# A change to a kernel

A Trainium2 kernel in raw Bass. Each change is traced through the code before it is run; then its result is given, and at the end why.

## The inputs

From the reference program:

~~~python
kernel_name = 'mk_vit_tower_cls_d1_tok_img512_r4_8c1fb7'
~~~

The reference program's inputs, by name, type and shape:

~~~text
x: float32 [32, 1, 128, 128]
cls_tok: float32 [1, 1, 128]
L0_tok_W1_w: float32 [128, 256]
L0_tok_W1_b: float32 [128]
L0_tok_W1_sw: float32 [128, 256]
L0_tok_W1_sb: float32 [128]
L0_tok_W2_w: float32 [128, 256]
L0_tok_W2_b: float32 [128]
L0_tok_W2_sw: float32 [128, 256]
L0_tok_W2_sb: float32 [128]
L0_tok_W3_w: float32 [128, 128]
L0_tok_W3_b: float32 [128]
L0_tok_eps_in1: float32 [256]
L0_tok_eps_out1: float32 [128]
L0_tok_eps_in2: float32 [256]
L0_tok_eps_out2: float32 [128]
L0_attn_Wq: float32 [128, 128]
L0_attn_bq: float32 [128]
L0_attn_Wk: float32 [128, 128]
L0_attn_bk: float32 [128]
L0_attn_Wv: float32 [128, 128]
L0_attn_bv: float32 [128]
L0_attn_Wo: float32 [128, 128]
L0_attn_bo: float32 [128]
L0_attn_rel_k: float32 [137, 16]
L0_attn_rel_v: float32 [137, 16]
L0_ffn_Wr: float32 [8, 128]
L0_ffn_br: float32 [8]
L0_ffn_W1: float32 [8, 128, 256]
L0_ffn_b1: float32 [8, 256]
L0_ffn_W2: float32 [8, 256, 128]
L0_ffn_b2: float32 [8, 128]
~~~

## The kernel

This version passes the check below. Parts that the changes do not touch are left out, as marked.

~~~python
from contextlib import ExitStack
import numpy as np
import concourse.bass as bass
from concourse import mybir
ALU = mybir.AluOpType
ACT = mybir.ActivationFunctionType
AX_X = mybir.AxisListType.X
F32 = mybir.dt.float32
F32R = mybir.dt.float32r
P = 128
IMG = 32
NPATCH = 64
PAIRS = IMG // 2
TOK = IMG * NPATCH
C = 128
PIX = 256
H, HD = 8, 16
# ... lines 18 to 20 left out
E = 8
FH = 256
BLK = 512
NBLK = TOK // BLK
# ... lines 25 to 29 left out
NT = PAIRS + 1
FB = ALL // 5
K_ID, K_PE, K_E8, K_VM, K_E8T = 0, 128, 256, 384, 512
K_PM, K_HP, K_KP, K_PR, K_PRIO = 640, 644, 646, 648, 664
K_ALL = 672
# ... lines 35 to 43 left out
def constants():
# ... lines 45 to 48 left out
    pos = np.arange(NPATCH, dtype=np.float32)[:, None]
    div = np.exp(np.arange(0, C, 2, dtype=np.float32) * np.float32(-np.log(10000.0) / C))
    ang = pos * div
    pe = np.stack([np.sin(ang), np.cos(ang)], axis=-1).reshape(NPATCH, C)
    k[:, K_PE:K_PE + C] = np.concatenate([pe, pe], axis=0)
    k[:, K_E8:K_E8 + P] = p // HD == c % H
    k[:, K_VM:K_VM + P] = p % 2 == (c // HD) % 2
    k[:, K_E8T:K_E8T + P] = p % H == c // HD
    k[:, K_PM:K_PM + 2] = (p // 32) % 2 == np.arange(2)
    k[:, K_HP:K_HP + 2] = (p // HD) % 2 == np.arange(2)
    k[:, K_KP:K_KP + 2] = p // NPATCH == np.arange(2)
    k[:, K_PR:K_PR + PAIRS] = p // H == np.arange(PAIRS)
    k[:, K_PRIO:K_PRIO + E] = E - np.arange(E)[None, :]
    return k
def vit_kernel(nc, consts, x, cls_tok, W1_w, W1_b, W1_sw, W1_sb, W2_w, W2_b, W2_sw, W2_sb, W3_w, W3_b,
               eps_in1, eps_out1, eps_in2, eps_out2, Wq, bq, Wk, bk, Wv, bv, Wo, bo, rel_k, rel_v,
               Wr, br, fW1, fb1, fW2, fb2, out):
    with ExitStack() as ctx:
        def sb(name, cols, parts=P):
            return ctx.enter_context(nc.sbuf_tensor(name, [parts, cols], F32))
        def sem(name):
            return ctx.enter_context(nc.semaphore(name))
        banks = ctx.enter_context(nc.psum_tensor("banks", [P, 8 * 512], F32))
        bank = [banks[:, 512 * i:512 * (i + 1)] for i in range(8)]
        kc = sb("kc", K_ALL)
        ident = kc[:, K_ID:K_ID + P]
        region_c = sb("region_c", PJ * IMG * QC)
        PT = region_c[:, :].rearrange("p (j b q) -> p j b q", j=PJ, b=IMG)
        gate = region_c[:, 2 * TOK:3 * TOK]
        region_d = sb("region_d", 2 * 2 * ALL)
        QP = region_d[:, 0:2 * TOK].rearrange("p (j b q) -> p j b q", j=2, b=IMG)
        QPf = region_d[:, 0:2 * TOK].rearrange("p (j t) -> p j t", j=2)
        HB = region_d[:, :].rearrange("p (u s t) -> p u s t", u=2, s=2)
        pc_rep = region_d[:, 2 * TOK + 64:2 * TOK + 576].rearrange("p (u h d) -> p u h d", u=4, h=H)
# ... lines 83 to 88 left out
        QT = sb("QT", ALL)
        xn2T = QT
        KT = sb("KT", NT * P)
        acc = KT[:, :].rearrange("p (t c) -> p t c", t=NT)
# ... lines 93 to 100 left out
        OTq = OT[:, :].rearrange("p (q b) -> p q b", b=IMG)
        OTc = sb("OTc", IMG)
        vbd = sb("vbd", IMG * C)
        VBD = vbd[:, :].rearrange("p (b c) -> p b c", b=IMG)
# ... lines 105 to 110 left out
        W3T = misc[:, M_W3:M_W3 + C]
        WrT = misc[:, M_WR:M_WR + E]
        relkT = misc[:, M_RK:M_RK + 129]
        relvT = misc[:, M_RV:M_RV + 65]
        xcT = misc[:, M_XC:M_XC + 1]
# ... lines 116 to 123 stand in the diff
        wq, wk, wv, wo = (wqkvo[:, i * C:(i + 1) * C] for i in range(4))
        rows = sb("rows", P)
        vecs = sb("vecs", NVEC)
        rel_rows = sb("rel_rows", 3 * C)
        wr = sb("wr", C)
        posb = sb("posb", C)
        bob = sb("bob", C)
        brb = sb("brb", E)
        b2s = sb("b2s", C)
        clsr = sb("clsr", C)
# ... lines 134 to 136 left out
        stats = sb("stats", NT * 6)
        mv = sb("mv", NT * 2)
        ve = sb("ve", NT)
        rstd = sb("rstd", NT)
        nmr = sb("nmr", NT)
        mhalf = sb("mhalf", 4)
        clsv = sb("clsv", 8)
        kcq = sb("kcq", NPATCH)
        vcq = sb("vcq", NPATCH)
        Sc = sb("Sc", PAIRS * H)
        cx = sb("cx", 2 * QC)
        p0d = sb("p0d", 4 * NPATCH)
        sml = sb("sml", 16)
        p0x = sb("p0x", IMG)
        ptt = sb("ptt", NPATCH)
        top = sb("top", 2 * H)
        ntop = sb("ntop", 2 * H)
        esum = sb("esum", 2 * H)
        rsum = sb("rsum", 2 * H)
        nSc = sb("nSc", PAIRS * H)
        PcA = sb("PcA", PAIRS * H)
        lg = sb("lg", NT * E)
        rt = sb("rt", 4 * NT * E)
        rs_ = sb("rs_", 2 * NT)
        combT = vbd[:, 0:5 * P]
        combP = vbd[:, 5 * P:10 * P]
        comb = combP.rearrange("p (t e) -> p t e", e=32)
        early = ExitStack()
        region_a = early.enter_context(nc.sbuf_tensor("region_a", [P, 8192], F32))
        xraw = region_a[:, 0:4096].rearrange("p (s n) -> p s n", s=2)
        xperm = region_a[:, 4096:8192]
        A2 = region_a[:, :].rearrange("p (j b q) -> p j b q", j=PJ, b=IMG)
        region_b = early.enter_context(nc.sbuf_tensor("region_b", [P, 4096], F32))
        xT = region_b[:, :].rearrange("p (r t) -> p r t", r=2)
        KM = region_b[:, :].rearrange("p (t s) -> p t s", s=2)
        early.close()
        w1_sb = sb("w1_sb", E * FH)
        w2_all = sb("w2_all", E * 2 * C)
        w2_sb = w2_all[:, :].rearrange("p (e s d) -> p e s d", e=E, s=2)
        w1_hi, w1_lo, x_hi, x_lo = (ctx.enter_context(nc.sbuf_tensor(n, [P, w], F32R)) for n, w in (
            ("w1_hi", E * FH), ("w1_lo", E * FH), ("x_hi", ALL), ("x_lo", ALL)))
        names = """d_const d_rows d_bias d_w1 d_w2 d_x0 d_x1 d_x2 d_small d_rel d_rvd d_attn d_ffn d_fw1 d_out w1hi_ok w1_split
        xlo_ok xloD_ok xhi_ok vec_ps vecs_ok eo_act ei_act wn_ok wnT_ps wnT_okA wnT_ok cls_n misc_ps misc_ok nb_ok d_w0
        d_cls d_w3 xperm_ok xT_ps xT_evA xT_evD g_ps gate_ok  in_ps xi_ok y_ps h0_ok ve_ok
        rstd_ok xn_ok xnT_ps xnT_ok vz_ok q_ps k_ps v_ps QT_ok KT_ok QP_ok KM_ok VBD_ok cls_ps clsv_ok a2_ps
# ... lines 182 to 188 stand in the diff
            n = [0]
            def link(ins):
                n[0] += 1
# ... lines 192 to 197 stand in the diff
            return i - 3 if i < 12 else 0 if i < 14 else i - 5 if i < 18 else i - 3
        def out_expert(e, g):
            return 5 + 5 * e + g
        def out_bank(u):
            return 4 + u % 4
# ... lines 203 to 205 left out
        relk8 = rel_k.unsqueeze(1)
        relv8 = rel_v.unsqueeze(1)
        @block.sync
        def _(sp_):
            xv = x.rearrange("(s b) o (i r) w -> s (b o i) (r w)", s=2, i=8)
            for half in range(2):
                sp_.dma_start(xraw[:, 0, half * 1024:(half + 1) * 1024],
                              xv[0, :, half * 1024:(half + 1) * 1024]).then_inc(S[f"d_x{half}"], 16)
            for r, b in ((V_EO1, eps_out1), (V_EO2, eps_out2), (V_B1, W1_b), (V_SB1, W1_sb), (V_B2, W2_b),
                         (V_SB2, W2_sb)):
                sp_.dma_start(rows[r:r + 1, :], b.unsqueeze(0)).then_inc(S["d_rows"], 16)
            for i, w in enumerate((W2_w, W2_sw)):
                sp_.dma_start(wprep[:, 2 + i, :], w).then_inc(S["d_w2"], 16)
            sp_.dma_start(xraw[:, 1, :], xv[1]).then_inc(S["d_x2"], 16)
            for i, w in enumerate((Wq, Wk, Wv, Wo)):
                sp_.dma_start(wqkvo[:, i * C:(i + 1) * C], w).then_inc(S["d_attn"], 16)
            for par in range(2):
                src = bass.AP(tensor=rel_v.tensor, offset=rel_v.offset + 5 * HD, ap=[[HD, NPATCH], [1, QC * HD]])
                sp_.dma_start(region_d[NPATCH * par:NPATCH * par + NPATCH, 3072:3072 + QC * HD], src).then_inc(S["d_rvd"], 16)
# ... lines 225 to 233 stand in the diff
            sp_.dma_start(w1_sb[:, :].rearrange("p (e h) -> p e h", e=E), fW1.rearrange("e d h -> d e h"))\
                .then_inc(S["d_fw1"], 16)
            sp_.dma_start(w2_sb, fW2.rearrange("e (s h) d -> h e s d", s=2)).then_inc(S["d_ffn"], 16)
            for g in range(5):
                sp_.wait_ge(S["acc_ok"], 5 + 5 * (E - 1) + g + 1)
                if g < 4:
                    for f in range(4):
                        sp_.dma_start(oq[f][:, 4 * g:4 * g + 4, :],
                                      acc[32 * f:32 * f + 32, 4 * g:4 * g + 4, :]).then_inc(S["d_out"], 16)
                else:
                    sp_.dma_start(out[:, 0, :], acc[0:IMG, PAIRS, :]).then_inc(S["d_out"], 16)
            sp_.wait_ge(S["d_out"], 16 * 17)
        @block.gpsimd
        def _(pool):
# ... lines 248 to 250 left out
            for r, b in ((V_BQ, bq), (V_BK, bk), (V_BV, bv)):
                g.dma_start(rows[r:r + 1, :], b.unsqueeze(0)).then_inc(S["d_bias"], 16)
            g.dma_start(clsr[0:IMG, :], cls_tok.rearrange("a b c -> (a b) c").to_broadcast([IMG, C]))\
                .then_inc(S["d_cls"], 16)
            g.dma_start(w3[:, :], W3_w).then_inc(S["d_w3"], 16)
            g.dma_start(rel_rows[:, 0:C].rearrange("p (h d) -> p h d", h=H),
                        relk8[4:132].to_broadcast([P, H, HD])).then_inc(S["d_rel"], 16)
            g.dma_start(rel_rows[0:1, C:2 * C].rearrange("p (h d) -> p h d", h=H),
                        relk8[132:133].to_broadcast([1, H, HD])).then_inc(S["d_rel"], 16)
            g.dma_start(rel_rows[0:65, 2 * C:3 * C].rearrange("p (h d) -> p h d", h=H),
                        relv8[4:69].to_broadcast([65, H, HD])).then_inc(S["d_rel"], 16)
            g.dma_start(wr[0:E, :], Wr).then_inc(S["d_rel"], 16)
            g.dma_start(posb[:, :], W3_b.unsqueeze(0).to_broadcast([P, C])).then_inc(S["d_small"], 16)
            g.dma_start(bob[:, :], bo.unsqueeze(0).to_broadcast([P, C])).then_inc(S["d_small"], 16)
            g.dma_start(brb[:, :], br.unsqueeze(0).to_broadcast([P, E])).then_inc(S["d_small"], 16)
            for c in range(4):
                g.dma_start(b2s[32 * c:32 * c + E, :], fb2).then_inc(S["d_small"], 16)
# ... lines 268 to 271 left out
            bb = [P, BLK // NPATCH, NPATCH]
# ... lines 273 to 276 left out
            def class_key(n):
                b = slice(n * BLK, (n + 1) * BLK)
                if n == 0:
# ... lines 280 to 283 left out
                    g.memset(q0w, 0.0).then_inc(S["q0z_ok"], 1)
                pool.wait_ge(S["QT_ok"], n + 1)
                g.tensor_tensor(tc_[:, b].rearrange("p (b q) -> p b q", q=NPATCH),
                                QT[:, b].rearrange("p (b q) -> p b q", q=NPATCH),
                                kcq[:, :].unsqueeze(1).to_broadcast(bb), ALU.mult).then_inc(S["tc_ok"], 1)
            for n in range(NBLK):
                deviation(n)
            for n in range(NBLK):
                class_key(n)
            pool.wait_ge(S["d_small"], 112)
            for n in range(NBLK):
# ... lines 295 to 300 stand in the diff
                if p >= 4:
                    pool.wait_ge(S["pc_ok"], p - 3)
                g.tensor_tensor(SP[p % 4][:, 512:520], ntop[:, o], nSc[:, p * H:(p + 1) * H], ALU.subtract)\
                    .then_inc(S["dc_ok"], 1)
            def normalised(p):
# ... lines 306 to 309 left out
                rv = r_[:, 0:2 * js].rearrange("p (j s) -> p j s", j=js).unsqueeze(3).to_broadcast([P, js, 2, NPATCH])
                g.tensor_tensor(ev, ev, rv, ALU.mult).then_inc(S["pn_ok"], 1)
                g.tensor_tensor(PcA[:, p * H:(p + 1) * H], e_[:, 512:520], r_, ALU.mult).then_inc(S["pc_ok"], 1)
            def repeat(u):
# ... lines 314 to 316 left out
                g.tensor_copy(pc_rep[:, 2 * (u % 2):2 * (u % 2) + 2, :, :].rearrange("p r h d -> p (r h) d"),
                              PcA[:, 16 * u:16 * u + 16].unsqueeze(2).to_broadcast([P, 16, HD]))\
                    .then_inc(S["rep_ok"], 1)
            for p in range(PAIRS + 2):
                if p < PAIRS:
                    difference(p)
                if p >= 2:
                    normalised(p - 2)
                    if p % 2 == 1:
# ... lines 326 to 336 stand in the diff
                pool.wait_ge(S["ve2_ok"], n + 1)
                g.tensor_tensor(rstd[0:m, t], ve[0:m, t], mhalf[0:m, 0:w], ALU.pow).then_inc(S["rstd2_ok"], 1)
                pool.wait_ge(S["rstd2_ok"], n + 1)
                pool.wait_ge(S["nm_ok"], n + 1)
# ... lines 341 to 354 stand in the diff
            link = chain(act, "act_c")
            a.dma_start(kc[:, :], consts).then_inc(S["d_const"], 16)
            for i, v in enumerate((eps_in1, eps_in2)):
                a.dma_start(ei[:, i * PIX:(i + 1) * PIX], v.unsqueeze(0).to_broadcast([P, PIX]))\
                    .then_inc(S["d_w1"], 16)
            def evac_xT(t):
# ... lines 361 to 363 left out
                a.activation(dst, bank[t % 2][:, :].rearrange("p (j m) -> p m j", j=4), ACT.Copy)\
                    .then_inc(S["xT_evA"], 1)
            def mish(n):
                b = slice(n * BLK, (n + 1) * BLK)
# ... lines 368 to 371 left out
            def root_sign(i):
                b = slice(i * PIX, (i + 1) * PIX)
# ... lines 374 to 377 left out
            for i, w in enumerate((W1_w, W1_sw)):
# ... lines 379 to 389 left out
            a.activation(wnT[:, 0:256], bank[3][:, 0:256], ACT.Copy).then_inc(S["wnT_okA"], 1)
# ... lines 391 to 397 left out
            a.activation(misc[:, :], bank[2][:, 128:128 + M_ALL], ACT.Copy).then_inc(S["misc_ok"], 1)
            mish(3)
            def evac_xn(n):
                b = slice(n * BLK, (n + 1) * BLK)
                act.wait_ge(S["xnT_ps"], n + 1)
                a.activation(xnT[:, b], bank[2 + n % 2][:, :], ACT.Copy).then_inc(S["xnT_ok"], 1)
            def evac_qk(n):
                b = slice(n * BLK, (n + 1) * BLK)
# ... lines 406 to 409 left out
                a.activation(KT[:, b], bank[7][:, :], ACT.Identity, bias=vecs[:, V_BK:V_BK + 1])\
                    .then_inc(S["KT_ok"], 1)
            def evac_v(n):
# ... lines 413 to 415 left out
                for b2 in range(2):
                    for s in range(2):
                        last = a.activation(
                            VBD[NPATCH * s:NPATCH * (s + 1), 8 * n + b2:8 * n + 8:2, :]
                            .rearrange("p r (j s d) -> p r j s d", s=2, d=HD)[:, :, :, s],
                            bank[n % 2][NPATCH * b2:NPATCH * (b2 + 1), :]
                            .rearrange("p (r j s d) -> p r j s d", r=4, s=2, d=HD)[:, :, :, s], ACT.Copy)
                last.then_inc(S["VBD_ok"], 1)
            for n in range(NBLK):
# ... lines 425 to 430 left out
            act.wait_ge(S["clsv_ok"], 1)
            for i in range(8):
                act.wait_ge(S["a2_ps"], i + 1)
                a.activation(A2[:, 0:2, :, 8 * i:8 * i + 8].rearrange("p j b q -> p (j b) q"),
                             bank[a2_bank(i, 0)].rearrange("p (q m) -> p m q", q=8), ACT.Copy)\
# ... lines 436 to 444 stand in the diff
                    a.activation(cx[:, :], cx[:, :], ACT.Exp, scale=SCALE).then_inc(S["cexp_ok"], 1)
                p = i - 1
                act.wait_ge(S["top_ok"], p + 1)
                if p >= 4:
                    act.wait_ge(S["pt_ps"], p - 3)
# ... lines 450 to 455 left out
                for h in range(H):
                    last = a.activation(dst[:, h // 2, h % 2], src[:, h // 2, h % 2], ACT.Exp, scale=SCALE,
# ... lines 458 to 463 left out
            a.activation(w1_hi[:, :], w1_sb[:, :], ACT.Copy).then_inc(S["w1hi_ok"], 1)
            def evac_x2(n):
                m = BLK if n < NBLK else IMG
                act.wait_ge(S["x2T_ps"], n + 1)
# ... lines 468 to 474 stand in the diff
                v = V_FB1 + 2 * e + s
                a.activation(HB[:, e % 2, s, blk * FB:(blk + 1) * FB], bank[h_bank(i)][:, 0:FB], ACT.Gelu,
                             bias=vecs[:, v:v + 1]).then_inc(S["gelu_ok"], 1)
            def norm2(n):
                act.wait_ge(S["nmr_ok"], n + 1)
                if n >= 2:
                    act.wait_ge(S["x2T_ps"], n - 1)
                m = P if n < NBLK else IMG
                for i in range(TPB if n < NBLK else 1):
                    t = n * TPB + i
                    last = a.activation(ST[n % 2][0:m, i * C:(i + 1) * C], KT[0:m, t * C:(t + 1) * C], ACT.Identity,
# ... lines 486 to 510 stand in the diff
            a.activation(combT[0:IMG, 4 * P:4 * P + IMG], bank[6][0:IMG, 0:IMG], ACT.Copy).then_inc(S["cT_ok"], 1)
            for i in range(18, 10 * E):
                gelu(i)
        @block.vector
        def _(dve):
            v = nc.vector
            link = chain(dve, "dve_c")
            def mark(ins):
                marks[0] += 1
                ins.then_inc(S["dve_m"], 1)
                return marks[0]
            def after(n):
                dve.wait_ge(S["dve_m"], n)
# ... lines 524 to 544 left out
            for w in range(2):
# ... lines 546 to 553 left out
                v.tensor_tensor(wn[:, w, :], wn[:, w, :], wprep[:, 2 * w, :], ALU.add).then_inc(S["wn_ok"], 1)
            link(v.tensor_tensor(nb[:, 2:4], vecs[:, V_SB1:V_SB2 + 1:3], eo[:, 6:8], ALU.mult))
            v.tensor_tensor(nb[:, 0:2], nb[:, 2:4], vecs[:, V_B1:V_B2 + 1:3], ALU.add).then_inc(S["nb_ok"], 1)
# ... lines 557 to 559 left out
            link(v.bn_stats(stats[0:1, 0:6], clsr[0:1, :]))
            link(v.bn_aggr(mv[0:1, 0:2], stats[0:1, 0:6]))
            v.tensor_scalar(clsn[0:1, 1:2], mv[0:1, 1:2], EPS, None, ALU.add).then_inc(S["ve_c"], 1)
            evac_xT(5)
            dve.wait_ge(S["wnT_ps"], 2)
            v.tensor_copy(wnT[:, 256:512], bank[3][:, 256:512]).then_inc(S["wnT_ok"], 1)
            dve.wait_ge(S["rstd_c"], 1)
            link(v.tensor_copy(sml[0:1, 0:1], clsn[0:1, 2:3]))
            v.tensor_scalar(clsn[0:1, :], clsr[0:1, :], mv[0:1, 0:1], sml[0:1, 0:1], ALU.subtract, ALU.mult)\
# ... lines 569 to 571 left out
            for s in range(2):
                v.tensor_scalar(RV[:, :, s, :], rvd, kc[:, K_KP + s:K_KP + s + 1], None, ALU.mult)
            dve.wait_ge(S["d_small"], 112)
            link(v.tensor_tensor(posb[:, :], posb[:, :], kc[:, K_PE:K_PE + C], ALU.add))
            def inner(n):
                b = slice(n * BLK, (n + 1) * BLK)
                dve.wait_ge(S["in_ps"], n + 1)
                dve.wait_ge(S["gate_ok"], n + 1)
                v.scalar_tensor_tensor(xi[:, b], bank[IN_BANKS[n]][:, :], nb[:, 1:2], gate[:, b], op0=ALU.add,
                                       op1=ALU.mult).then_inc(S["xi_ok"], 1)
            def embed(n):
                b = slice(n * BLK, (n + 1) * BLK)
                dve.wait_ge(S["y_ps"], n + 1)
                v.tensor_tensor(h0[:, b].rearrange("p (t c) -> p t c", c=C),
                                bank[Y_BANKS[n]][:, :].rearrange("p (t c) -> p t c", c=C),
                                posb[:, :].unsqueeze(1).to_broadcast([P, TPB, C]), ALU.add)\
# ... lines 588 to 590 left out
            def moments(src, n, w, m, done):
# ... lines 592 to 598 left out
                if done == "ve2_ok":
                    v.tensor_scalar(nmr[0:m, n * TPB:n * TPB + w], both[:, :, 0], -1.0, None, ALU.mult)\
                        .then_inc(S["nm_ok"], 1)
                v.tensor_scalar(ve[0:m, n * TPB:n * TPB + w], both[:, :, 1],
                                EPS, None, ALU.add).then_inc(S[done], 1)
# ... lines 604 to 628 left out
            for s in range(2):
                v.tensor_scalar(RKB[:, :, s], relkT, kc[:, K_HP + s:K_HP + s + 1], None, ALU.mult)\
                    .then_inc(S["relkb_ok"], 1)
# ... lines 632 to 636 left out
            v.tensor_tensor(clsv[:, 5:6], clsv[:, 2:3], relvT[:, 64:65], ALU.add).then_inc(S["clsv_ok"], 1)
# ... lines 638 to 659 left out
            def red(g):
                dve.wait_ge(S["tcT_ps"], g + 1)
                v.tensor_reduce(Sc[:, g * 32:g * 32 + 32], bank[4 + g][:, :].rearrange("p (m d) -> p m d", d=HD), axis=AX_X,
                                op=ALU.add).then_inc(S["tc_red"], 1)
# ... lines 664 to 670 left out
            def add(p):
# ... lines 672 to 677 left out
                v.tensor_tensor(ST[p % 2].rearrange("p (g j m) -> p g j m", g=2, j=2),
                                banks[:, 0:1024].rearrange("p (g h j m) -> p g h j m", g=2, h=2, j=2)[:, :, 0],
                                A2[:, :, 2 * p:2 * p + 2, :].rearrange("p (g j) b q -> p g j (b q)", g=2), ALU.add)\
                    .then_inc(S["st_ok"], 1)
            def softmax(p, r, new, u):
                if r is not None:
                    q = slice(8 * (r % 2), 8 * (r % 2) + 8)
                    dve.wait_ge(S["e_ok"], r + 1)
                    total = mark(v.tensor_tensor(esum[:, q], esum[:, q], SP[r % 4][:, 512:520], ALU.add))
                if p is not None:
                    o = slice(8 * (p % 2), 8 * (p % 2) + 8)
# ... lines 689 to 692 left out
                if p is not None:
# ... lines 694 to 697 left out
                    v.scalar_tensor_tensor(ntop[:, o], top[:, o], -SCALE, nSc[:, p * H:(p + 1) * H], op0=ALU.mult,
# ... lines 699 to 708 left out
                if new is not None:
                    add(new)
            def probs(p):
                dve.wait_ge(S["pt_ps"], p + 1)
                v.tensor_copy(PT[:, :, 2 * p:2 * p + 2, 0:NPATCH],
# ... lines 714 to 716 left out
            def class_scores():
# ... lines 718 to 722 left out
                v.tensor_tensor(cv[:, :, 0:NPATCH], cps, m2.unsqueeze(2).to_broadcast([P, 2, NPATCH]), ALU.subtract)
                v.tensor_scalar(cv[:, :, NPATCH], m2, -1.0, c00, ALU.mult, ALU.add).then_inc(S["cx_ok"], 1)
            def class_probs():
                dve.wait_ge(S["cexp_ok"], 1)
                link(v.tensor_reduce(r2, cv, axis=AX_X, op=ALU.add))
                link(v.reciprocal(sml[:, 8:10], r2))
                v.tensor_tensor(p0d[:, :].rearrange("p (b s k) -> p b s k", b=2, s=2),
                                cv[:, :, 0:NPATCH].unsqueeze(2).to_broadcast([P, 2, 2, NPATCH]),
                                sml[:, 8:10].unsqueeze(2).unsqueeze(3).to_broadcast([P, 2, 2, NPATCH]), ALU.mult)
                link(v.tensor_tensor(sml[:, 10:12], cv[:, :, NPATCH], sml[:, 8:10], ALU.mult))
                v.tensor_tensor(p0x[:, :].rearrange("p (r b) -> p r b", b=2),
                                kc[:, K_PR:K_PR + PAIRS].unsqueeze(2).to_broadcast([P, PAIRS, 2]),
                                sml[:, 10:12].unsqueeze(1).to_broadcast([P, PAIRS, 2]), ALU.mult)\
                    .then_inc(S["p0d_ok"], 1)
            def class_turned():
                dve.wait_ge(S["p0T_ps"], 1)
                for b2 in range(2):
                    pv = bank[6][:, b2 * P:(b2 + 1) * P].rearrange("p (r j s) -> p r j s", r=PAIRS, j=PJ)
                    tv = ptt[:, :].rearrange("p (r j) -> p r j", j=PJ)
                    link(v.tensor_scalar(tv, pv[:, :, :, 1], kc[:, K_KP + 1:K_KP + 2], None, ALU.mult))
                    last = v.scalar_tensor_tensor(PT[:, :, b2:IMG:2, NPATCH].rearrange("p j r -> p r j"),
                                                  pv[:, :, :, 0], kc[:, K_KP:K_KP + 1], tv, op0=ALU.mult,
                                                  op1=ALU.add)
# ... lines 746 to 748 left out
            add(0)
            red(3)
            dve.wait_ge(S["tc_red"], 4)
            link(v.tensor_scalar(nSc[:, :], Sc[:, :], -SCALE, None, ALU.mult))
            def outputs(u):
                dve.wait_ge(S["w1_ps"], u + 1)
                o = bank[6 + u % 2][:, 0:4 * QC].rearrange("p (b q) -> p b q", b=4)
                dve.wait_ge(S["pcx_ok"], u + 1)
                v.scalar_tensor_tensor(OTq[:, :, 4 * u:4 * u + 4].rearrange("p q b -> p b q"), o[:, :, 0:NPATCH],
                                       vecs[:, V_BV:V_BV + 1], own(u), op0=ALU.add, op1=ALU.add)
                v.tensor_copy(OTc[:, 4 * u:4 * u + 4], o[:, :, NPATCH]).then_inc(S["w1_ev"], 1)
# ... lines 760 to 765 stand in the diff
                v.tensor_tensor(own(u), bank[u % 2][:, 256:512].rearrange("p (b q) -> p b q", q=NPATCH),
                                vcq[:, :].unsqueeze(1).to_broadcast([P, 4, NPATCH]), ALU.mult)\
                    .then_inc(S["pcx_ok"], 1)
            for p in range(PAIRS + 6):
                softmax(p if p < PAIRS else None, p - 2 if 0 <= p - 2 < PAIRS else None,
                        p + 1 if p + 1 < PAIRS else None, (p - 5) // 2 if 5 <= p < 20 and p % 2 == 1 else None)
                if p == PAIRS + 1:
# ... lines 773 to 775 left out
                    rv = rsum[:, 8 * ((PAIRS - 1) % 2) + 2 * js:8 * ((PAIRS - 1) % 2) + 8]\
                        .rearrange("p (j s) -> p j s", j=js).unsqueeze(3).to_broadcast([P, js, 2, NPATCH])
# ... lines 778 to 789 left out
            def attended(n):
                dve.wait_ge(S["w2_ps"], n + 1)
                o = OT[:, n * BLK:(n + 1) * BLK]
                v.tensor_tensor(o, bank[REL_BANKS[n]][:, :], o, ALU.add).then_inc(S["o_ok"], 1)
            def attended_class():
                dve.wait_ge(S["w2_ps"], 5)
                link(v.scalar_tensor_tensor(OTc[:, :], bank[4][:, 0:IMG], vecs[:, V_BV:V_BV + 1], OTc[:, :],
                                            op0=ALU.add, op1=ALU.add))
                v.scalar_tensor_tensor(OTc[:, :], bank[4][:, IMG:2 * IMG], clsv[:, 5:6], OTc[:, :], op0=ALU.mult,
                                       op1=ALU.add).then_inc(S["oc_ok"], 1)
            def residual(n):
                if n < NBLK:
                    dve.wait_ge(S["d_h0q"], 64)
                    dve.wait_ge(S["op_ps"], n + 1)
                    b = slice(n * BLK, (n + 1) * BLK)
                    v.tensor_tensor(KT[:, b], bank[OP_BANKS[n]][:, :], h0[:, b], ALU.add)\
                        .then_inc(S["h1_ok"], 1)
                    dve.wait_ge(S["h1_ok"], n + 1)
                    moments(KT, n, TPB, P, "ve2_ok")
# ... lines 809 to 830 stand in the diff
            cb = comb[:, 0:NT, 0:E]
            m1 = rs_[:, 0:NT]
# ... lines 833 to 838 stand in the diff
                            brb[:, :].unsqueeze(1).to_broadcast([P, PAIRS, E]), ALU.add)
            link(v.tensor_tensor(lv[0:IMG, PAIRS, :], lp[0:IMG, PAIRS, :], brb[0:IMG, :], ALU.add))
            link(v.tensor_reduce(m1, lv, axis=AX_X, op=ALU.max))
            v.tensor_tensor(lv, lv, over(m1), ALU.subtract).then_inc(S["lg_ok"], 1)
            dve.wait_ge(S["lexp_ok"], 1)
            link(v.tensor_reduce(m1, lv, axis=AX_X, op=ALU.add))
            link(v.reciprocal(rs_[:, NT:2 * NT], m1))
            link(v.tensor_tensor(ra, lv, over(rs_[:, NT:2 * NT]), ALU.mult))
# ... lines 847 to 851 left out
            link(v.scalar_tensor_tensor(rc, rb, -2.0, ra, op0=ALU.mult, op1=ALU.add))
# ... lines 853 to 857 left out
            link(v.tensor_tensor(rd, rb, rc, ALU.add))
            v.tensor_tensor(cb, ra, rd, ALU.mult).then_inc(S["comb_ok"], 1)
            accv = KT[:, 0:TOK].rearrange("p (g c d) -> p g c d", g=4, c=4)
            def base(u):
                dve.wait_ge(S["base_ps"], u + 1)
                if u < 4:
                    v.tensor_tensor(accv[:, :, u], bank[out_bank(u)].rearrange("p (g d) -> p g d", g=4),
                                    accv[:, :, u], ALU.add).then_inc(S["acc_ok"], 1)
                else:
                    v.tensor_tensor(acc[0:IMG, PAIRS, :], bank[out_bank(u)][0:IMG, 0:C], acc[0:IMG, PAIRS, :],
                                    ALU.add).then_inc(S["acc_ok"], 1)
            for u in range(5):
                base(u)
            for e in range(E):
                for g in range(5):
                    u = out_expert(e, g)
                    dve.wait_ge(S["y2_ps"], 5 * e + g + 1)
                    dve.wait_ge(S["acc_ok"], 5 if e == 0 else u - 4)
                    for i in range(4 if g < 4 else 1):
                        t = 4 * g + i
                        m = P if t < PAIRS else IMG
                        last = v.scalar_tensor_tensor(acc[0:m, t, :], bank[out_bank(u)][0:m, i * C:(i + 1) * C],
                                                      comb[0:m, t, e:e + 1], acc[0:m, t, :],
                                                      op0=ALU.mult, op1=ALU.add)
                    last.then_inc(S["acc_ok"], 1)
        @block.tensor
        def _(pe):
            t_ = nc.tensor
            def mm(o, l, r, start=True, stop=True):
                return t_.matmul(o, l, r, start=start, stop=stop)
# ... lines 888 to 896 left out
            def embed1(w, n):
                b = slice(n * BLK, (n + 1) * BLK)
# ... lines 899 to 904 left out
                mm(o[:, :], WnT[:, w, 0, :], xT[:, 0, b], True, False)
                mm(o[:, :], WnT[:, w, 1, :], xT[:, 1, b], False, True)\
                    .then_inc(S["g_ps" if w == 0 else "in_ps"], 1)
            def keep_warm(times, spare=7):
                for _ in range(times):
                    mm(bank[spare][:, 0:P], ident, ident)
            pe.wait_ge(S["d_const"], 16)
            keep_warm(2)
# ... lines 913 to 971 left out
            def queries_keys(n):
# ... lines 973 to 976 left out
                mm(bank[6][:, :], wq, xnT[:, b]).then_inc(S["q_ps"], 1)
                if n:
                    pe.wait_ge(S["KT_ok"], n)
                mm(bank[7][:, :], wk, xnT[:, b]).then_inc(S["k_ps"], 1)
# ... lines 981 to 992 left out
            mm(bank[2][:, CLS:CLS + 1], wq, xcT)
            mm(bank[2][:, CLS + 1:CLS + 2], wk, xcT)
            mm(bank[2][:, CLS + 2:CLS + 3], wv, xcT).then_inc(S["cls_ps"], 1)
# ... lines 996 to 1021 left out
            keep_warm(3, spare=4)
            pe.wait_ge(S["QP_ok"], 4)
            pe.wait_ge(S["xnT_ok"], 4)
            pe.wait_ge(S["relkb_ok"], 2)
            for i in range(8):
# ... lines 1027 to 1031 left out
                for q8 in range(8):
                    q = 8 * i + q8
                    for g in range(2):
                        r = slice(HALF * g, HALF * (g + 1))
                        last = mm(bank[a2_bank(i, g)][:, q8 * HALF:(q8 + 1) * HALF],
# ... lines 1037 to 1043 left out
            def scores(p):
# ... lines 1045 to 1048 left out
                else:
                    pe.wait_ge(S["st_ok"], p)
                if p >= 6 and p % 2 == 0:
                    turn_pc((p - 6) // 2)
                for b2 in range(2):
                    im = 2 * p + b2
                    for g in range(2):
                        r = slice(HALF * g, HALF * (g + 1))
                        o = bank[g][:, 0:256].rearrange("p (j b q) -> p j b q", j=2, b=2)
                        last = mm(o[:, :, b2, :],
                                  KM[r, im * NPATCH:(im + 1) * NPATCH, :].rearrange("p t s -> p (t s)"), QP[r, :, im, :])
                last.then_inc(S["s1_ps"], 1)
            def turn_scores(p):
                pe.wait_ge(S["st_ok"], p + 1)
                if p >= 2:
                    pe.wait_ge(S["top_ok"], p - 1)
                    pe.wait_ge(S["e_ok"], p - 1)
# ... lines 1066 to 1077 stand in the diff
                    pe.wait_ge(S["half_ok"], 1)
                if p >= 2:
                    pe.wait_ge(S["pt_ok"], p - 1)
                elif p == 0:
                    pe.wait_ge(S["tc_red"], 2)
# ... lines 1083 to 1085 left out
            def values(p):
# ... lines 1087 to 1092 left out
                for b2 in range(2):
                    im = 2 * p + b2
                    c0 = (im % 4) * QC
                    for j in range(PJ):
                        last = mm(bank[6 + u % 2][32 * j:32 * j + 32, c0:c0 + QC], VBD[:, im, 32 * j:32 * j + 32],
# ... lines 1098 to 1106 left out
                                        pc_rep[:, 2 * (u % 2) + i, :, :].rearrange("p h d -> p (h d)"), ident)
                last.then_inc(S["pcT_ps"], 1)
            scores(0)
            for p in range(PAIRS + 5):
                if p < PAIRS:
# ... lines 1112 to 1121 stand in the diff
                    for b2 in range(2):
                        last = t_.transpose(bank[6][:, b2 * P:(b2 + 1) * P], p0d[:, b2 * P:(b2 + 1) * P], ident)
                    last.then_inc(S["p0T_ps"], 1)
                if PAIRS <= p < PAIRS + 2:
                    if p == PAIRS:
                        pe.wait_ge(S["pcx_ok"], 5)
                    keep_warm(5 if p == PAIRS else 3, spare=0)
# ... lines 1129 to 1135 left out
            def relative(n, part):
                if n == 2:
                    pe.wait_ge(S["w1_ev"], 8)
                if n == 3:
                    pe.wait_ge(S["pcx_ok"], 8)
                for i in part:
                    q = 16 * n + i
                    for j in range(PJ):
                        last = mm(bank[REL_BANKS[n]][32 * j:32 * j + 32, i * IMG:(i + 1) * IMG],
                                  RVBD[:, 32 * (63 - q):32 * (63 - q) + 32], PT[:, j, :, q])
                if 15 in part:
                    last.then_inc(S["w2_ps"], 1)
            def relative_class():
                mm(bank[4][:, IMG:2 * IMG], kc[:, K_E8T:K_E8T + P], p0x[:, :])
                for j in range(PJ):
                    last = mm(bank[4][32 * j:32 * j + 32, 0:IMG], RVBD[:, 32 * NPATCH:32 * NPATCH + 32],
                              PT[:, j, :, NPATCH])
                last.then_inc(S["w2_ps"], 1)
            def project(n):
# ... lines 1155 to 1157 left out
                for i in range(TPB):
                    t = n * TPB + i
                    last = mm(bank[OP_BANKS[n]][:, i * C:(i + 1) * C], OT[:, t * P:(t + 1) * P], wo)
                last.then_inc(S["op_ps"], 1)
            def turn2(n):
# ... lines 1163 to 1175 stand in the diff
                    t = slice(blk * FB, (blk + 1) * FB)
                    o = bank[h_bank(i)][:, 0:FB]
                    mm(o, w1_hi[:, w], x_hi[:, t], True, False)
                    mm(o, w1_lo[:, w], x_hi[:, t], False, False)
                    mm(o, w1_hi[:, w], x_lo[:, t], False, True).then_inc(S["h_ps"], 1)
            def router(n):
                pe.wait_ge(S["x2T_ok"], n + 1)
                for t in range(4 * n, 4 * n + TPB if n < NBLK else NT):
                    m = P if t < PAIRS else IMG
# ... lines 1185 to 1192 stand in the diff
            project(1)
            relative(2, late)
            relative(3, early)
            project(2)
# ... lines 1197 to 1235 stand in the diff
                    t = 4 * g + i
                    m = P if t < PAIRS else IMG
                    for s in range(2):
                        last = mm(bank[out_bank(u)][0:m, i * C:(i + 1) * C], HB[:, e % 2, s, t * P:t * P + m],
                                  w2_sb[:, e, s, :], s == 0, s == 1)
                last.then_inc(S["y2_ps"], 1)
            pe.wait_ge(S["d_ffn"], 16)
            pe.wait_ge(S["gelu_ok"], 14)
            pe.wait_ge(S["comb_ok"], 1)
            pe.wait_ge(S["x2T_ok"], 5)
            for g in range(4):
                t_.transpose(bank[5][:, g * P:(g + 1) * P], combP[:, g * P:(g + 1) * P], ident)
            t_.transpose(bank[6][0:IMG, 0:IMG], combP[0:IMG, 4 * P:4 * P + IMG], ident[0:IMG, 0:IMG])\
                .then_inc(S["cT_ps"], 1)
            pe.wait_ge(S["d_small"], 112)
            pe.wait_ge(S["cT_ok"], 2)
            def base(c, g, m=P):
                r = slice(32 * c, 32 * c + E)
                o = bank[out_bank(c)][0:m, g * P:(g + 1) * P] if g < 4 else bank[out_bank(4)][0:m, 0:C]
                return mm(o, combT[r, g * P:g * P + m], b2s[r, :])
            for g in range(4):
                for c in range(4):
                    last = base(c, g)
                    if g == 3:
                        last.then_inc(S["base_ps"], 1)
            up(1, 4)
            pe.wait_ge(S["acc_ok"], 1)
            base(0, 4, IMG).then_inc(S["base_ps"], 1)
            for e in range(E):
                for g in range(5):
                    down(e, g)
                if e + 2 < E:
                    for blk in range(5):
                        up(e + 2, blk)
# ... lines 1270 to 1274 left out
def kernel(**inputs):
# ... lines 1276 to 1285 left out
    args.append(nc.dram_tensor("out_0", (IMG, QC, C), _mybir.dt.float32, kind="ExternalOutput").ap())
# ... lines 1287 to 1289 left out
~~~

## The check

Each version is built for the chip and then run in the instruction-level simulator with its race detector on. The run must end, and the outputs must be finite and agree with the reference within bounds. A version can fail by a data race, a semaphore race, a deadlock, NaN or inf, wrong values, a read of memory that it has not written, or a refusal by the build. The simulator fills memory that was never written with NaN and refuses most reads of bytes that still belong to an earlier tile. The race detector takes semaphore waits and drains, with what follows from them, as order. Queue order serves between TensorE's matmuls and transposes, except in the row-tile case below; on another engine it does not order a compute instruction's write after an earlier compute instruction's read, whatever the distance. It also counts as data races, when nothing orders them, two engines on one PSUM bank and 32-partition quadrant, reads included; two matmuls from different row tiles of one tiling mode into one bank and quadrant; and two Pool instructions in which different Q7 cores both read or both write the same 16 partitions, the cores being counted from each operand's start partition. A wait on an engine's compute instruction covers its earlier compute instructions. Most reads of SBUF or PSUM bytes last written under another tensor's name are refused, padding included.

## Change 1, to the kernel above

~~~diff
--- before.py
+++ after.py
@@ -116,8 +116,8 @@
         relk_bd = sb("relk_bd", 258)
         RKB = relk_bd[:, :].rearrange("p (r s) -> p r s", s=2)
         wnT = sb("wnT", 512)
-        q0w = wnT[:, 0:248]
-        q0r = wnT[:, 256:384]
+        q0w = wnT[:, 0:56]
+        q0r = wnT[:, 64:96]
         WnT = wnT[:, :].rearrange("p (w r o) -> p w r o", w=2, r=2)
         w3 = sb("w3", C)
         wqkvo = sb("wqkvo", 4 * C)
@@ -182,7 +182,7 @@
         a2_evA a2_evD kcq_ok tc_ok q0z_ok q0_ok tcT_ps tc_red c0_ps cx_ok cexp_ok p0d_ok p0T_ps ptc_ok pc_m ve_c
         rstd_c s1_ps st_ok s_ps top_ok dc_ok e_ok r_ok half_ok pn_ok pc_ok pt_ps pt_ok w1_ps w1_ev rep_ok pcT_ps pcx_ok
         w2_ps o_ok oc_ok op_ps opc_ps h1_ok h1a_ok h1c_ok ve2_ok rstd2_ok xn2_ok x2T_ps x2T_ok  lg_ps
-        lg_ok lexp_ok comb_ok cT_ps cT_ok base_ps acc_ok h_ps gelu_ok y2_ps h0o_ok d_h0s d_h0q nm_ok nmr_ok relkb_ok dve_c dve_m act_c
+        lg_ok lexp_ok comb_ok cT_ps cT_ok base_ps acc_ok h_ps gelu_ok y2_ps cz_ok lz_ok cb_ok h0o_ok d_h0s d_h0q nm_ok nmr_ok relkb_ok dve_c dve_m act_c
         pool_c""".split()
         S = {n: sem(n) for n in names}
         def chain(eng, name):
@@ -192,6 +192,9 @@
                 ins.then_inc(S[name], 1)
                 eng.wait_ge(S[name], n[0])
             return link
+        UNITS = [(e, blk, s) for blk in range(5) for e in range(2) for s in range(2)]
+        UNITS += [(e, blk, s) for e in range(2, E) for blk in range(5) for s in range(2)]
+        unit = {u: i for i, u in enumerate(UNITS)}
         def h_bank(i):
             return i % 4 if i < 12 else 5 + i - 12 if i < 14 else (i - 2) % 4
         def h_before(i):
@@ -225,9 +228,11 @@
             ov = out.rearrange("(r b) t c -> b t r c", b=2)
             oq = out[:, 1:QC, :].rearrange("b (t f) c -> f b t c", f=4)
             sp_.wait_ge(S["h0o_ok"], 1)
+            sp_.wait_ge(S["st_ok"], 5)
             for b2 in range(2):
                 sp_.dma_start(ov[b2, 1:QC, :, :], h0v[64 * b2:64 * b2 + 64, :, :]).then_inc(S["d_h0s"], 16)
             sp_.wait_ge(S["d_h0s"], 32)
+            sp_.wait_ge(S["st_ok"], 10)
             for f in range(4):
                 sp_.dma_start(h0v[32 * f:32 * f + 32, :, :], oq[f]).then_inc(S["d_h0q"], 16)
             sp_.wait_ge(S["st_ok"], PAIRS)
@@ -295,6 +300,8 @@
                 hv = h0[:, n * BLK:(n + 1) * BLK].rearrange("p (t c) -> p t c", c=C)
                 ins = g.tensor_tensor(hv, hv, bob[:, :].unsqueeze(1).to_broadcast([P, TPB, C]), ALU.add)
             ins.then_inc(S["h0o_ok"], 1)
+            g.memset(lg[:, PAIRS * E:NT * E], 0.0).then_inc(S["lz_ok"], 1)
+            g.tensor_tensor(clsr[0:IMG, :], clsr[0:IMG, :], bob[0:IMG, :], ALU.add).then_inc(S["cb_ok"], 1)
             def difference(p):
                 o = slice(8 * (p % 2), 8 * (p % 2) + 8)
                 pool.wait_ge(S["top_ok"], p + 1)
@@ -326,11 +333,6 @@
                         repeat((p - 3) // 2)
             pool.wait_ge(S["w1hi_ok"], 1)
             g.tensor_tensor(w1_lo[:, :], w1_sb[:, :], w1_hi[:, :].bitcast(F32), ALU.subtract).then_inc(S["w1_split"], 1)
-            def low(n):
-                b = slice(n * BLK, n * BLK + (BLK if n < NBLK else IMG))
-                pool.wait_ge(S["xhi_ok"], n + 1)
-                pool.wait_ge(S["x2T_ok"], n + 1)
-                g.tensor_tensor(x_lo[:, b], xn2T[:, b], x_hi[:, b].bitcast(F32), ALU.subtract).then_inc(S["xlo_ok"], 1)
             def deviation2(n):
                 m, w = (P, TPB) if n < NBLK else (IMG, 1)
                 t = slice(n * TPB, n * TPB + w)
@@ -341,14 +343,9 @@
                 g.tensor_tensor(nmr[0:m, t], nmr[0:m, t], rstd[0:m, t], ALU.mult).then_inc(S["nmr_ok"], 1)
             deviation2(0)
             deviation2(1)
-            low(0)
             deviation2(2)
-            low(1)
             deviation2(3)
             deviation2(4)
-            low(2)
-            low(3)
-            low(4)
         @block.scalar
         def _(act):
             a = nc.scalar
@@ -436,9 +433,9 @@
                     .then_inc(S["a2_evA"], 1)
                 if i == 1:
                     act.wait_ge(S["q0z_ok"], 1)
-                    a.activation(q0w[:, 120:128], kc[:, K_E8:K_E8 + H], ACT.Copy, scale=clsv[:, 0:1])\
+                    a.activation(q0w[:, 24:32], kc[:, K_E8:K_E8 + H], ACT.Copy, scale=clsv[:, 0:1])\
                         .then_inc(S["q0_ok"], 1)
-                    a.activation(q0r, kc[:, K_E8:K_E8 + P], ACT.Copy, scale=clsv[:, 0:1]).then_inc(S["q0_ok"], 1)
+                    a.activation(q0r, kc[:, K_E8:K_E8 + 32], ACT.Copy, scale=clsv[:, 0:1]).then_inc(S["q0_ok"], 1)
             for i in range(1, PAIRS + 1):
                 if i == 4:
                     act.wait_ge(S["cx_ok"], 1)
@@ -468,7 +465,7 @@
                 a.activation(x_hi[:, n * BLK:n * BLK + m], bank[7][:, 0:m], ACT.Copy).then_inc(S["xhi_ok"], 1)
                 a.activation(xn2T[:, n * BLK:n * BLK + m], bank[7][:, 0:m], ACT.Copy).then_inc(S["x2T_ok"], 1)
             def gelu(i):
-                e, s, blk = i // 10, i % 2, (i // 2) % 5
+                e, blk, s = UNITS[i]
                 act.wait_ge(S["h_ps"], i + 1)
                 if e >= 2 and i % 10 == 0:
                     act.wait_ge(S["y2_ps"], 5 * (e - 1))
@@ -486,25 +483,27 @@
                                         bias=nmr[0:m, t:t + 1], scale=rstd[0:m, t:t + 1])
                 last.then_inc(S["xn2_ok"], 1)
             norm2(0)
+            evac_x2(0)
             norm2(1)
-            evac_x2(0)
+            for i in range(2):
+                gelu(i)
+            evac_x2(1)
             norm2(2)
-            evac_x2(1)
-            gelu(0)
-            gelu(1)
+            for i in range(2, 4):
+                gelu(i)
+            evac_x2(2)
             norm2(3)
             norm2(4)
-            evac_x2(2)
-            gelu(2)
-            gelu(3)
             evac_x2(3)
+            for i in range(4, 8):
+                gelu(i)
             evac_x2(4)
-            for i in range(4, 8):
+            for i in range(8, 10):
                 gelu(i)
             act.wait_ge(S["lg_ok"], 1)
             a.activation(lg[:, :], lg[:, :], ACT.Exp).then_inc(S["lexp_ok"], 1)
             a.preload_act_table_set("gelu_and_others")
-            for i in range(8, 18):
+            for i in range(10, 18):
                 gelu(i)
             act.wait_ge(S["cT_ps"], 1)
             a.activation(combT[:, 0:4 * P], bank[5][:, :], ACT.Copy).then_inc(S["cT_ok"], 1)
@@ -760,6 +759,8 @@
             def own(u):
                 return tmpx[:, 256 * (u % 2):256 * (u % 2) + 256].rearrange("p (b q) -> p b q", q=NPATCH)
             def class_key(u):
+                if u == 0:
+                    dve.wait_ge(S["cb_ok"], 1)
                 dve.wait_ge(S["pcT_ps"], u + 1)
                 if u >= 2:
                     dve.wait_ge(S["w1_ev"], u - 1)
@@ -809,22 +810,30 @@
                 else:
                     dve.wait_ge(S["h1c_ok"], 1)
                     moments(KT, n, 1, IMG, "ve2_ok")
-            link(v.memset(lg[:, PAIRS * E:NT * E], 0.0))
-            link(v.memset(combP, 0.0))
-            link(v.tensor_tensor(clsr[0:IMG, :], clsr[0:IMG, :], bob[0:IMG, :], ALU.add))
+            def low(n):
+                b = slice(n * BLK, n * BLK + (BLK if n < NBLK else IMG))
+                dve.wait_ge(S["xhi_ok"], n + 1)
+                v.tensor_tensor(x_lo[:, b], bank[7][:, 0:BLK if n < NBLK else IMG], x_hi[:, b].bitcast(F32),
+                                ALU.subtract).then_inc(S["xlo_ok"], 1)
             attended(0)
             attended(1)
             residual(0)
             attended(2)
             residual(1)
+            low(0)
             attended(3)
             attended_class()
             residual(2)
+            low(1)
             residual(3)
             dve.wait_ge(S["opc_ps"], 1)
             v.tensor_tensor(KT[0:IMG, TOK:TOK + C], bank[6][0:IMG, 0:C], clsr[0:IMG, :], ALU.add)\
                 .then_inc(S["h1c_ok"], 1)
             residual(4)
+            low(2)
+            v.memset(combP, 0.0).then_inc(S["cz_ok"], 1)
+            low(3)
+            low(4)
             lv = lg[:, :].rearrange("p (t e) -> p t e", e=E)
             full = [P, NT, E]
             ra, rb, rc, rd = (rt[:, i * NT * E:(i + 1) * NT * E].rearrange("p (t e) -> p t e", e=E) for i in range(4))
@@ -833,6 +842,8 @@
             prio = kc[:, K_PRIO:K_PRIO + E].unsqueeze(1).to_broadcast(full)
             def over(r):
                 return r.unsqueeze(2).to_broadcast(full)
+            dve.wait_ge(S["cz_ok"], 1)
+            dve.wait_ge(S["lz_ok"], 1)
             dve.wait_ge(S["lg_ps"], 5)
             lp = bank[4][:, 256:256 + NT * E].rearrange("p (t e) -> p t e", e=E)
             v.tensor_tensor(lv[:, 0:PAIRS, :], lp[:, 0:PAIRS, :],
@@ -1066,12 +1077,14 @@
                 for j in range(PJ):
                     last = t_.transpose(bank[2 + p % 2][:, j * P:(j + 1) * P], ST[p % 2][:, j * P:(j + 1) * P], ident)
                 last.then_inc(S["s_ps"], 1)
-            def class_products(pairs):
-                for r in pairs:
-                    if r == 0:
-                        pe.wait_ge(S["q0_ok"], 2)
-                        pe.wait_ge(S["tc_red"], 4)
-                    mm(bank[7][:, 0:P], q0w[:, 120 - H * r:248 - H * r], KT[:, r * P:(r + 1) * P], r == 0, False)
+            def class_products(i):
+                if i == 0:
+                    pe.wait_ge(S["q0_ok"], 2)
+                    pe.wait_ge(S["tc_red"], 4)
+                for g in range(4):
+                    r = 4 * g + i
+                    mm(bank[7][32 * g:32 * g + 32, 0:P], q0w[:, 24 - H * i:56 - H * i], KT[:, r * P:(r + 1) * P],
+                       i == 0, False)
             def turn_probs(p):
                 pe.wait_ge(S["pn_ok"], p + 1)
                 if p == PAIRS - 1:
@@ -1112,10 +1125,13 @@
                     turn_scores(p)
                 if p + 1 < PAIRS:
                     scores(p + 1)
-                if p < 3:
-                    class_products(range(6 * p, min(6 * p + 6, PAIRS)))
-                if p == 2:
-                    mm(bank[7][:, 0:P], q0r, relkT[:, 65:129].unsqueeze(1).to_broadcast([P, 2, NPATCH]), False, True)
+                if p < 2:
+                    class_products(2 * p)
+                    class_products(2 * p + 1)
+                if p == 1:
+                    for g in range(4):
+                        mm(bank[7][32 * g:32 * g + 32, 0:P], q0r,
+                           relkT[:, 65:129].unsqueeze(1).to_broadcast([P, 2, NPATCH]), False, True)
                     mm(bank[7][:, P:P + 1], kc[:, K_E8:K_E8 + P], clsv[:, 4:5]).then_inc(S["c0_ps"], 1)
                 if p == 4:
                     pe.wait_ge(S["p0d_ok"], 1)
@@ -1163,13 +1179,14 @@
                 pe.wait_ge(S["xn2_ok"], n + 1)
                 if n:
                     pe.wait_ge(S["x2T_ok"], n)
+                    pe.wait_ge(S["xlo_ok"], n)
                 for i in range(TPB if n < 4 else 1):
                     m = P if n < 4 else IMG
                     last = t_.transpose(bank[7][:, i * P:i * P + m], ST[n % 2][0:m, i * C:(i + 1) * C], ident[0:m, 0:m])
                 last.then_inc(S["x2T_ps"], 1)
             def up(e, blk):
                 for s in range(2):
-                    i = 10 * e + 2 * blk + s
+                    i = unit[e, blk, s]
                     if h_before(i) > 0:
                         pe.wait_ge(S["gelu_ok"], h_before(i))
                     w = slice(e * FH + s * P, e * FH + (s + 1) * P)
@@ -1185,8 +1202,12 @@
                     last = mm(bank[4][0:m, 256 + t * E:256 + (t + 1) * E], xn2T[:, t * P:t * P + m], WrT)
                 last.then_inc(S["lg_ps"], 1)
             early, late = range(0, 8), range(8, 16)
-            relative(0, range(16))
-            relative(1, early)
+            def filled(n, part):
+                for i in range(part[0], part[-1] + 1, 4):
+                    relative(n, range(i, i + 4))
+                    keep_warm(1, spare=1)
+            filled(0, range(16))
+            filled(1, early)
             project(0)
             relative(1, late)
             relative(2, early)
@@ -1197,39 +1218,42 @@
             turn2(0)
             relative(3, late)
             relative_class()
-            turn2(1)
+            pe.wait_ge(S["h1_ok"], 1)
+            keep_warm(2, spare=1)
             project(3)
             pe.wait_ge(S["oc_ok"], 1)
             mm(bank[6][0:IMG, 0:C], OTc[:, :], wo).then_inc(S["opc_ps"], 1)
             pe.wait_ge(S["w1_split"], 1)
             pe.wait_ge(S["o_ok"], 4)
-            pe.wait_ge(S["h1_ok"], 1)
             pe.wait_ge(S["xlo_ok"], 1)
             up(0, 0)
+            turn2(1)
             router(0)
-            turn2(2)
             pe.wait_ge(S["h1_ok"], 3)
+            up(1, 0)
             pe.wait_ge(S["xlo_ok"], 2)
             up(0, 1)
+            turn2(2)
             router(1)
-            turn2(3)
-            turn2(4)
+            up(1, 1)
             pe.wait_ge(S["xlo_ok"], 3)
             up(0, 2)
+            turn2(3)
             router(2)
+            pe.wait_ge(S["h1_ok"], 4)
+            pe.wait_ge(S["h1c_ok"], 1)
+            up(1, 2)
+            turn2(4)
+            pe.wait_ge(S["xlo_ok"], 4)
+            up(0, 3)
             router(3)
             router(4)
-            pe.wait_ge(S["xlo_ok"], 4)
-            up(0, 3)
+            up(1, 3)
             pe.wait_ge(S["xlo_ok"], 5)
             up(0, 4)
-            pe.wait_ge(S["h1_ok"], 4)
-            pe.wait_ge(S["h1c_ok"], 1)
-            for blk in range(4):
-                up(1, blk)
             def down(e, g):
                 need = min(5, ((g + 1) * BLK + FB - 1) // FB)
-                pe.wait_ge(S["gelu_ok"], 10 * e + 2 * need)
+                pe.wait_ge(S["gelu_ok"], unit[e, need - 1, 1] + 1)
                 u = out_expert(e, g)
                 pe.wait_ge(S["acc_ok"], u - 3)
                 for i in range(4 if g < 4 else 1):
~~~

### Trace

1. The diff, in order.
- `q0w` shrinks to `wnT[:, 0:56]` and `q0r` moves to `wnT[:, 64:96]`.
- Semaphores `cz_ok`, `lz_ok` and `cb_ok` are added, with `UNITS` and `unit`.
- Sync gains waits `st_ok` 5 and 10.
- Pool takes the `lg` tail memset and the `clsr` add, and loses `low`.
- ACT rewrites its q0 copies, the `gelu` index and the tail order.
- DVE gets a `cb_ok` wait, `low(n)` reading `bank[7]`, a later place for its `combP` memset and two waits.
- PE tiles `class_products` by 32 columns into bank 7, adds an `xlo_ok` wait in `turn2`, renumbers `up`, adds warm matmuls on bank 1, reorders the tail and changes the count in `down`.

2. q0 widths. For i = 0..3, `q0w[:, 24 - H * i:56 - H * i]` is 24:56, 16:48, 8:40 and 0:32, all inside 56. ACT fills 24:32, so output row 8i+h of group g carries head h of pair 4g+i, row 8r+h as before. `q0r` needs 32 columns of a pattern with period 8, and `kc[:, K_E8:K_E8 + 32]` supplies them. The layout is unchanged.

3. Does `start` on i == 0 in four column groups harm a sibling? The Trainium skill's PSUM page says a first matmul clears the bank only on the quadrants it writes. Group g writes partitions 32g..32g+31, one quadrant, so each group starts itself once. The `c0_ps` matmul in column 128 clears bits only after all four `q0r` matmuls have stopped. The products now finish at p = 1, and the first waits `q0_ok` 2 and `tc_red` 4 are kept.

4. Sync waits. `st_ok` comes from `add(0..15)`, which need none of the `h0` stores. The first reader of `d_h0q` is `residual`, after the pair loop. No cycle appears.

5. Pool `clsr` add. The operand `bob` is covered by `d_small` 112. Could DVE still be reading `clsr[0:1, :]`? Those reads end in the normalised class row, which feeds `xcT` through `misc`; PE's use of it and ACT's later `QT` evacuation precede Pool's `QT_ok` waits. The exact `cls_n` wait is in left-out lines. DVE's later read follows `dve.wait_ge(S["cb_ok"], 1)` at u = 0. The `lg` tail is guarded by `lz_ok`. `combP` has one DVE writer and `cz_ok` is waited.

6. `low` on DVE. The operands are `bank[7]` and `x_hi.bitcast(F32)`, so one PSUM input, which is legal, with output to `x_lo` in SBUF. Its only wait is `dve.wait_ge(S["xhi_ok"], n + 1)`. ACT's evacuation runs:
`a.activation(x_hi..., bank[7][:, 0:m], ACT.Copy).then_inc(S["xhi_ok"], 1)`
`a.activation(xn2T..., bank[7][:, 0:m], ACT.Copy).then_inc(S["x2T_ok"], 1)`.
Question: can DVE read bank 7 while the second copy reads it? For n = 0, `xhi_ok` = 1 covers the first copy only, and a wait on an instruction covers earlier ones, not the next. The Pool version had waited `x2T_ok` as well; that wait went with the removed block.

7. Does another edge order them? Before `low(0)`, DVE has run `attended(0..2)` and `residual(0..1)`. These wait on `w2_ps`, `d_h0q`, `op_ps` 2 and `h1_ok`; `project(1)` is issued on PE before `turn2(0)`, so it says nothing about ACT's second copy. In the other direction ACT does not wait on `xlo_ok` between the copies. Both accesses cover partitions 0..127 of bank 7. The Trainium skill's PSUM page states that a ScalarE read with a VectorE read on one bank and quadrant collides, whichever bytes are touched. The check counts reads too. The pair is unordered, and the same holds at n = 1 to 4. PE's overwrite is guarded by `x2T_ok` n and `xlo_ok` n, so only this read pair is exposed.

8. Tail order, tested for a cycle. Units: blk 0 gives 0..3, blk 1 gives 4..7, `(0,2,s)` gives 8 and 9, `(1,2,s)` gives 10 and 11. PE: `up(0, 0)` has `h_before` ≤ 0; `turn2(1)` needs `norm2(1)`, issued by ACT before `gelu(0)`. `up(1, 0)` is units 2 and 3. `up(0, 1)` is units 4 and 5, needing `gelu_ok` 1 and 2. `turn2(2)` needs `norm2(2)` and `evac_x2(1)`. `up(1, 1)` is units 6 and 7, needing 3 and 4, met by `gelu(0..3)`.

9. Next on PE comes `up(0, 2)`: i = 8, `h_before(8)` = 8 - 3 = 5, so `gelu(4)` must be done. ACT's order is `evac_x2(2)`, `norm2(3)`, `norm2(4)`, `evac_x2(3)`, then `gelu(4..7)`. `evac_x2(3)` waits `x2T_ps` 4, incremented by `turn2(3)`, which PE issues after `up(0, 2)`. PE waits for `gelu(4)`, ACT waits for `turn2(3)`: this cycle closes as printed. It lies after `low(0)`, since PE passed `xlo_ok` 1 long before, and after `low(2)`, since PE waits `xlo_ok` 3 just ahead of it.

10. `down` for e = 0, g = 0: need = ceil(512/FB), and the count is the unit index plus one, covering both s and all earlier units. The warm matmuls write bank 1, and whether its last reader is finished depends partly on left-out lines. This does not alter the ranking.

11. Two faults stand. The unordered ACT and DVE reads of bank 7 occur at `low(0)`, and no wait separates them on any schedule. The PE/ACT cycle at unit 8 is also certain but is reached later in the run. With the detector active, the bank conflict should be reported first; if the hang preempts the report, the result would be a deadlock instead. The forecast is a data race.

Verdict before the run: it fails with a data race (chance of passing: 3 in 100).

### Result

The version failed with a data race.

~~~text
PsumBankConflict: PSUM bank conflict (core 0): PE WRITE(banks) and the earlier DVE READ(banks) both use PSUM bank 1, partitions 0-31, and nothing orders them: the earlier instruction is DVE instruction #256 and engine PE is only synchronized with DVE instructions through #255.
Prior Instruction I-1380 : DVE TensorTensor wait:S[w1_ev]>=6 out=[dt.float32@tmpx_set+256:[[512, 128], [1, 256]]] in=[dt.float32@banks_set+768:[[4096, 128], [1, 256]], dt.float32@vcq_set:[[64, 128], [0, 4], [1, 64]]] op=AluOpType.mult  update:S[pcx_ok]++1
Current Instruction I-2642 :  PE Matmult out=[dt.float32@banks_set+512:[[4096, 128], [1, 128]]] in=[dt.float32@kc_set:[[672, 128], [1, 128]], dt.float32@kc_set:[[672, 128], [1, 128]]] start_tensor_calc=True stop_tensor_calc=True tile_size=(128, 128) tile_position=(0, 0) 
~~~

## Trying a fix

Step 10 left this open. The earlier instruction, DVE #256, waits `w1_ev` >= 6, so it is `class_key(7)`, reading `bank[1][:, 256:512]` and raising `pcx_ok` to 8. The PE write is `keep_warm(1, spare=1)` in the new `filled`. PE is ordered only through DVE #255; its printed `pcx_ok` 8 wait stands in `relative(3)`, too late. A repair that keeps the warm matmuls on bank 1 must order the first warm matmul after #256; a wait inside `filled`, after `relative`, leaves the first four real products unheld. The same slip stands in steps 6 and 7: `low` must wait for ACT's second copy, which `x2T_ok` counts. Step 9's cycle needs `gelu(4)` and `gelu(5)` ahead of `evac_x2(3)`, since units 8 and 9 require `gelu_ok` 5 and 6.

~~~diff
--- before.py
+++ after.py
@@ -495,6 +495,8 @@
             norm2(3)
             norm2(4)
+            for i in range(4, 6):
+                gelu(i)
             evac_x2(3)
-            for i in range(4, 8):
+            for i in range(6, 8):
                 gelu(i)
             evac_x2(4)
@@ -813,5 +815,5 @@
             def low(n):
                 b = slice(n * BLK, n * BLK + (BLK if n < NBLK else IMG))
-                dve.wait_ge(S["xhi_ok"], n + 1)
+                dve.wait_ge(S["x2T_ok"], n + 1)
                 v.tensor_tensor(x_lo[:, b], bank[7][:, 0:BLK if n < NBLK else IMG], x_hi[:, b].bitcast(F32),
                                 ALU.subtract).then_inc(S["xlo_ok"], 1)
@@ -1206,4 +1208,5 @@
                 for i in range(part[0], part[-1] + 1, 4):
                     relative(n, range(i, i + 4))
+                    pe.wait_ge(S["pcx_ok"], 8)
                     keep_warm(1, spare=1)
             filled(0, range(16))
~~~

The `pcx_ok` 8 wait covers DVE #256, and DVE needs no `relative` product before it, so no cycle follows. `x2T_ok` covers both ACT copies. Units 4 and 5 are issued before `turn2(2)`, so their early `gelu` calls can finish and free `up(0, 2)`. The remaining risk is the left-out bank tables: the two warm matmuls after `h1_ok` 1 are safe only if bank 1 does not hold `relative(3)`, which the placement of that wait makes likely. Chance of passing: 80 in 100.

The patched version passed the check.

The pass bears out that the bank 1 conflict is gone; the wait before the first filler cures it. The other hunks, for bank 7 and unit 8, were not tested alone, and the patched version was not run on a chip. "first four real products" is false: `range(i, i + 4)` gives four positions, and `for j in range(PJ)` gives `PJ` products each. PE meets the added `pcx_ok` wait six times, and five of these are redundant; the first also holds the products that PE issues after it until `class_key(7)` has run. That bank 1 does not hold `relative(3)` was a guess, because `REL_BANKS` is left out.

## Why change 1 failed

The rule is in the check: two engines on one PSUM bank and quadrant must be ordered, whatever the columns. The old kernel had no warm matmul here; which bank its `relative(3, ...)`, behind `pcx_ok` 8, writes is not printed.

The Trainium skill's PSUM page says that such a PE write and DVE read, if they overlap in time, raise `PSUM_COLLISION` and can corrupt the read. A chip would be exposed too.

The trace in hindsight. The outcome was reached by a wrong cause. Steps 6, 7 and 11 rested on the bank 7 reads; the message names bank 1, PE against DVE.
- Step 5: "`combP` has one DVE writer". The memset and the last product, `v.tensor_tensor(cb, ra, rd, ALU.mult)`, both write it, the second through `comb`; the `cz_ok` wait orders the two.
- Step 10 came to the right place but dropped it: "This does not alter the ranking". It was the conflict reported, and the last reader, `class_key(7)`, is printed.
- Step 11: "Two faults stand". The bank 1 conflict makes at least three.

The ACT and DVE reads of bank 7 and the wait cycle at unit 8 follow from printed lines, but no run showed either. The patched version has neither: `low` waits `x2T_ok` in place of `xhi_ok` and still reads `bank[7]`, and units 4 and 5 now come before `evac_x2(3)`.

To carry over. When filler matmuls are added to a spare PSUM bank, find the last earlier access of any other engine to that bank and quadrant, at any column, and see that a PE wait before the first filler covers it, directly or through other waits; a wait that PE meets only after that filler does not count. The next access by another engine must in turn be ordered after the last filler.
